# A change to a kernel

A Trainium2 kernel in raw Bass. Each change is traced through the code before it is run; then its result is given, and at the end why.

## The inputs

From the reference program:

~~~python
kernel_name = 'mk_conv_attn_hybrid_d4_conv_nchw512_r4_bdd4ac'
~~~

The reference program's inputs, by name, type and shape:

~~~text
x: float32 [2, 128, 16, 16]
L0_conv_wq: float32 [16, 128]
L0_conv_bq: float32 [16]
L0_conv_wk: float32 [16, 128]
L0_conv_bk: float32 [16]
L0_conv_wv: float32 [128, 128]
L0_conv_bv: float32 [128]
L0_conv_gamma_pos: float32 [1]
L0_conv_gamma_chan: float32 [1]
L0_conv_alpha: float32 [1]
L0_conv_beta: float32 [1]
L1_conv_weight: float32 [128, 128, 3, 3]
L1_conv_bias: float32 [128]
L1_conv_mask_weight: float32 [128]
L1_conv_filter: float32 [128, 1]
L2_attn_W_Q: float32 [128, 128]
L2_attn_b_Q: float32 [128]
L2_attn_W_K: float32 [128, 128]
L2_attn_b_K: float32 [128]
L2_attn_W_V: float32 [128, 128]
L2_attn_b_V: float32 [128]
L2_attn_W_O: float32 [128, 128]
L2_attn_b_O: float32 [128]
L2_ffn_Wr: float32 [8, 128]
L2_ffn_br: float32 [8]
L2_ffn_W1: float32 [8, 128, 256]
L2_ffn_b1: float32 [8, 256]
L2_ffn_W2: float32 [8, 256, 128]
L2_ffn_b2: float32 [8, 128]
L3_attn_l_in_w: float32 [384, 128]
L3_attn_l_in_b: float32 [384]
L3_attn_l_out_w: float32 [128, 128]
L3_attn_l_out_b: float32 [128]
L3_attn_g_in_w: float32 [384, 128]
L3_attn_g_in_b: float32 [384]
L3_attn_g_out_w: float32 [128, 128]
L3_attn_g_out_b: float32 [128]
L3_attn_ffn_w1: float32 [512, 128]
L3_attn_ffn_b1: float32 [512]
L3_attn_ffn_w2: float32 [128, 512]
L3_attn_ffn_b2: float32 [128]
L3_attn_ln1_g: float32 [128]
L3_attn_ln1_b: float32 [128]
L3_attn_ln2_g: float32 [128]
L3_attn_ln2_b: float32 [128]
L3_ffn_gate_w: float32 [128, 16]
L3_ffn_routing_bias: float32 [16]
L3_ffn_w1: float32 [16, 128, 1365]
L3_ffn_w2: float32 [16, 128, 1365]
L3_ffn_w3: float32 [16, 1365, 128]
L3_ffn_sw1: float32 [128, 1365]
L3_ffn_sw2: float32 [128, 1365]
L3_ffn_sw3: float32 [1365, 128]
~~~

## The kernel

This version passes the check below. Parts that the changes do not touch are left out, as marked.

~~~python
from contextlib import ExitStack
import concourse.bass as bass
from concourse import mybir
F32 = mybir.dt.float32
BF16 = mybir.dt.bfloat16
F32R = mybir.dt.float32r
ALU = mybir.AluOpType
ACT = mybir.ActivationFunctionType
AX = mybir.AxisListType
C = 128
B = 2
SIDE = 16
PIX = SIDE * SIDE
N = B * PIX
NT = N // 128
C8 = C // 8
GROUP = 4
HEADS, HD = 8, 16
# ... lines 19 to 21 left out
E3, K3, H3 = 16, 4, 1365
HT = -(-H3 // 128)
H_LAST = H3 - (HT - 1) * 128
H_PAD = HT * 128
SLOTS = 128
HALF = SLOTS // 2
BLOCKS = -(-N // HALF)
STREAMS = {(0, 0): (0, 7, 8, 15), (1, 0): (14, 9, 6, 1), (0, 1): (13, 10, 5, 2), (1, 1): (3, 4, 11, 12)}
RUN = E3 // len(STREAMS)
MIN_PAIRS = 7
MAX_PAIRS = 20
NI = MAX_PAIRS + 2
STEPS3 = 2 * NI
ROW_ID, ROW_WEIGHT, ROW_EXPERT, ROW_W = C, C + 1, C + 1 + K3, C + 1 + 2 * K3
# ... lines 36 to 71 left out
EDGE_Q, EDGE_K = 2 * WINDOW, 4 * WINDOW
EDGE = EDGE_Q * HEADS
ROWS4 = 4
# ... lines 75 to 81 stand in the diff
PAIRS = [(0, 1), (2, 3)]
# ... lines 83 to 90 stand in the diff
        def sem(name):
            if name not in sems:
                sems[name] = ctx.enter_context(nc.semaphore(name))
            return sems[name]
        def sb(name, shape, dt=F32):
            return ctx.enter_context(nc.sbuf_tensor(name, shape, dt))
# ... lines 97 to 116 left out
        bank = [ctx.enter_context(nc.psum_tensor(f"bank{i}", [128, 512], F32)) for i in range(8)]
# ... lines 118 to 136 left out
        ident = sb("ident", [128, 128])
# ... lines 138 to 154 left out
        blank = sb("blank", [128, ROW_W])
        earlier_bf = sb("earlier_bf", [128, 128], BF16)
        ones_bf = sb("ones_bf", [128, 128], BF16)
        slot_no = sb("slot_no", [128, (BLOCKS + 1) * HALF])
# ... lines 159 to 196 left out
        token_rows = sb("token_rows", [128, NT, ROW_W])
# ... lines 198 to 205 left out
        nothing = sb("nothing", [1, 1])
# ... lines 207 to 219 left out
        qmax = sb("qmax", [128, NT * HEADS])
# ... lines 221 to 223 left out
        rd2 = sb("rd2", [128, NT * HEADS])
# ... lines 225 to 238 left out
        q3 = [[room("keys", [128, N]) for half in range(2)] for s in "gl"]
        k3 = [[room("keys", [128, N]) for half in range(2)] for s in "gl"]
        vg = late("early", [128, NT, HEADS, 32])
        vl = late("early", [128, B * len(WINDOWS), HEADS, 32])
        q_edge = sb("q_edge", [128, HALVES, B, EDGE_Q, HEADS])
        nmax_edge = sb("nmax_edge", [128, B])
        p_edge = sb("p_edge", [128, B, EDGE_K])
        p_edgeT = sb("p_edgeT", [128, B, EDGE])
        nmax3 = late("early", [128, NT, HALVES, 128])
# ... lines 248 to 254 stand in the diff
        m3 = sb("m3", [128, NT])
        NS = len(STREAMS)
        e3 = sb("e3", [128, NT, K3])
        s3 = sb("s3", [128, NT])
        lgm3 = sb("lgm3", [128, NT, K3])
        best = sb("best", [128, NT, 8])
        best_at = sb("best_at", [128, NT, 8], mybir.dt.uint32)
        best_no = token_rows[:, :, ROW_EXPERT:ROW_EXPERT + K3]
        same = room("mixture", [128, NT, K3, E3])
# ... lines 264 to 269 stand in the diff
        chosen_no = sb("chosen_no", [128, NT * K3])
        row_base = sb("row_base", [128, NT * K3])
        row_no = sb("row_no", [128, NT * K3], mybir.dt.int32)
        halves = sb("halves", [128, E3])
        keys3 = sb("keys3", [128, E3])
        keys_left = sb("keys_left", [128, E3])
# ... lines 276 to 287 left out
        plan_int = sb("plan_int", [1, 2, 2, NI, 2], mybir.dt.int32)
# ... lines 289 to 298 left out
        slot_rows = sb("slot_rows", [128, 2, ROW_W])
        spread = sb("spread", [128, 2, N], F32R)
# ... lines 301 to 307 left out
        def _(sp):
# ... lines 309 to 326 left out
            def load_down(p, x, a3):
# ... lines 328 to 330 left out
                sp.dma_start(w3[p][x][0:H_LAST, HT - 1, :], a3[full:H3, :]).then_inc(sem(f"down_in{p}{x}"), 16)
# ... lines 332 to 338 left out
            def expert(k, x):
                return sp.value_load(plan_int[0:1, 0, x, :, :].rearrange("a i l -> a (i l)")[:, bass.ds(k, 1)],
                                     min_val=0, max_val=E3 - 1)
            def is_other(k, x):
                return sp.value_load(plan_int[0:1, 1, x, :, :].rearrange("a i l -> a (i l)")[:, bass.ds(k, 1)],
                                     min_val=0, max_val=1)
# ... lines 345 to 353 left out
            sp.wait_ge(sem("sb_mm"), HT)
# ... lines 355 to 361 left out
            def load_step(p, k):
# ... lines 363 to 366 left out
                for x in range(2):
                    with sp.If(other[x] > 0):
                        load_up(p, x, *up_weights(e[x]))
                    with sp.If(other[x] < 1):
                        sp.sem_inc(sem(f"up_in{p}{x}"), 32)
                sp.wait_ge(sem("down_mm"), k + 1)
                sp.sem_inc(sem("down_seen"), 1)
                for x in range(2):
                    with sp.If(other[x] > 0):
# ... lines 376 to 381 stand in the diff
                load_step(1, 2 * i)
                load_step(0, 2 * i + 1)
            single = sp.value_load(pairs_int[0:1, 1:2], min_val=0, max_val=1)
# ... lines 385 to 392 left out
        def _(pool):
# ... lines 394 to 397 left out
            def make(ins):
                made[0] += 1
                ins.then_inc(sem("pool_step"), 1)
                pool.wait_ge(sem("pool_step"), made[0])
# ... lines 402 to 433 left out
            make(select(edge_band[:], [[-HEADS, EDGE_K]], 2 * WINDOW * HEADS, 1, ALU.is_ge, MASKED))
            make(nc.gpsimd.tensor_copy(ident_bf[:], ident[:]))
            make(nc.gpsimd.memset(earlier_bf[:], 1.0))
            make(select(earlier_bf[:], [[1, 128]], -1, -1, ALU.is_ge, 0.0))
            make(nc.gpsimd.iota(slot_no[:], pattern=[[1, (BLOCKS + 1) * HALF]], base=0, channel_multiplier=0,
                                allow_small_or_imprecise_dtypes=True))
# ... lines 440 to 447 stand in the diff
            make(nc.gpsimd.memset(order[:], 0.0))
            for (x, l), ranks in STREAMS.items():
                for j, r in enumerate(ranks):
                    to = (2 * x + l) * RUN + j
                    make(nc.gpsimd.memset(order[:, to, r:r + 1], 1.0))
            pool.sem_inc(sem("masks_made"), 1)
# ... lines 454 to 460 left out
            make(nc.gpsimd.memset(vg[:, :, :, HD:HD + 1], 1.0))
            make(nc.gpsimd.memset(vl[:, :, :, HD:HD + 1], 1.0))
            pool.sem_inc(sem("values_made"), 1)
            pool.wait_ge(sem("plan_ready"), 1)
# ... lines 465 to 470 stand in the diff
            for t in range(NT):
                for c in range(K3):
# ... lines 473 to 481 stand in the diff
            tr = nc.tensor.transpose
            def keep_warm(b, products):
                for _ in range(products):
                    mm(bank[b][:, :], ones_bf[:], ones_bf[:].unsqueeze(1).broadcast_to([128, 4, 128]),
                       start=True, stop=True)
            pe.sem_inc(sem("expert2_mm"), CREDIT)
            pe.sem_inc(sem("down_mm"), 1)
            pe.sem_inc(sem("scatter_mm"), 1)
            pe.sem_inc(sem("b3_mm"), len(GROUPS))
# ... lines 491 to 564 left out
            def ln_transpose(k, b, spare):
                keep_warm(spare, WARM_NORM[k])
                for t in range(NT):
                    pe.wait_ge(sem("y_ready"), NT * turn_of(k) + t + 1)
                    tr(bank[b + t // 2][:, 128 * (t % 2):128 * (t % 2) + 128], y[k][:, t, :], ident[:]).then_inc(sem("yT_mm"), 1)
# ... lines 570 to 609 left out
            for t in range(NT):
                last = tr(bank[3][:, 128 * t:128 * t + 128], eq[:, t, :], ident[:])
            last.then_inc(sem("eqT_mm"), 1)
            pe.wait_ge(sem("eqT_ready"), 1)
            pe.wait_ge(sem("kv_ready"), 2)
            for t in range(NT):
                last = mm(bank[4][:, HEADS * t:HEADS * t + HEADS], eqT[:, 128 * t:128 * t + 128], ksum[:, t // 2, :],
                          start=True, stop=True)
            last.then_inc(sem("den2_mm"), 1)
            for b in range(B):
                last = mm(bank[6][:, PIX * b:PIX * b + PIX], kv[:, b, :], eqT[:, PIX * b:PIX * b + PIX],
                          start=True, stop=True)
            last.then_inc(sem("num2_mm"), 1)
            pe.wait_ge(sem("rden2_ready"), 1)
            for t in range(NT):
                last = mm(bank[7][:, 128 * t:128 * t + 128],
                          rden2[:, t, :, :].rearrange("p h c -> p (h c)"), ident[:],
                          start=True, stop=True)
            last.then_inc(sem("spread2_mm"), 1)
# ... lines 629 to 707 left out
            def add_band(to):
                mm(to[:, :], ident_bf[:], band[:].unsqueeze(1).broadcast_to([128, 4, 128]), start=True, stop=False,
                   skip_group_check=True)
            def score(to, s, half, r, one, other, n, first):
                rows4 = slice(32 * r, 32 * r + 32)
                return mm(to, one[s][half][rows4, first[0]:first[0] + 128], other[s][half][rows4, first[1]:first[1] + n],
# ... lines 714 to 723 stand in the diff
                        if v == 0:
# ... lines 725 to 754 stand in the diff
                if kind == "g":
                    for half in range(HALVES):
                        for r in tiles:
                            last = score(to[r][:, PIX * half:PIX * half + PIX], 0, half, r, k3, q3, PIX, (at + 128 * j, at))
                else:
                    for r in tiles:
                        add_band(to[r])
                    for t in range(2):
                        for half in range(HALVES):
                            for r in tiles:
                                part = 128 * (2 * t + half)
                                last = score(to[r][:, part:part + 128], 1, half, r, k3, q3, 128, (at + 128 * t, at + 128 * t))
                last.then_inc(sem("scoreT_mm"), len(tiles) // 2)
            def edge_scores():
                pe.wait_ge(sem("q_edge_ready"), 1)
                pe.wait_ge(sem("qk3_ready"), 6)
                for b in range(B):
                    start = b * PIX + WINDOWS[1][0]
                    to = bank[7][0:EDGE, EDGE_K * b:EDGE_K * b + EDGE_K]
# ... lines 774 to 778 left out
            def turn_edges():
                pe.wait_ge(sem("edge3_ready"), B)
                for b in range(B):
                    last = tr(bank[7][0:EDGE_K, 128 + EDGE * b:128 + EDGE * b + EDGE], p_edge[0:EDGE, b, :],
                              ident[0:EDGE, 0:EDGE])
                last.then_inc(sem("edge3_mm"), 1)
            def attend_global(u):
# ... lines 786 to 793 stand in the diff
                        last = mm(bank[4 + n][r:r + 32, a * PIX:a * PIX + PIX], vg[:, 2 * b + j, 4 * a + i, :],
                                  p3[:, u % 2, i, PIX * a:PIX * a + PIX], start=(j == 0 and a == 0), stop=(j == 1),
                                  tile_position=(0, r), skip_group_check=True)
                last.then_inc(sem("attend3"), 1)
            def attend_local(u, a):
                _, b, _ = UNITS[u]
# ... lines 800 to 806 stand in the diff
                    for i in range(ROWS4):
                        r, h = 32 * i, 4 * a + i
                        if w == 1:
                            keys, p = slice(0, EDGE_K), p_edgeT[0:EDGE_K, b, :].rearrange("p (q h) -> p q h", h=HEADS)[:, :, h]
                        else:
                            part = 128 * (w + a) - start
                            keys, p = slice(0, 128), p3[:, u % 2, i, part + first:part + end]
# ... lines 814 to 842 stand in the diff
                    pe.wait_ge(sem("ob3_ready"), 2 * s + b + 1 + (half if b and s else 0))
                    for t in range(2):
                        last = mm(to[:, 128 * t:128 * t + 128], ob3[:, b, s, half, 128 * t:128 * t + 128],
# ... lines 846 to 857 left out
            for pair in PAIRS:
                maximum_scores(2, pair)
            global_values()
            edge_scores()
            for pair in PAIRS:
# ... lines 863 to 904 stand in the diff
            for f in range(FT):
# ... lines 906 to 937 left out
            def places():
                pe.wait_ge(sem("chosen_ready"), 1)
                flat = chosen_bf[:].rearrange("p t e -> p (t e)")
                mm(bank[6][:, 0:NT * E3], earlier_bf[:], flat, start=True, stop=False, skip_group_check=True)
                for t in range(NT - 1):
                    mm(bank[6][:, E3 * (t + 1):E3 * NT].rearrange("p (t e) -> p t e", e=E3), ones_bf[:],
                       chosen_bf[:, t, :].unsqueeze(1).broadcast_to([128, NT - 1 - t, E3]),
                       start=False, stop=False, skip_group_check=True)
                for t in range(NT):
# ... lines 947 to 952 stand in the diff
            def scatter(p):
                mm(bank[7][:, :], ye_hi[:, p, :], spread[:, p, :], start=False, stop=False, skip_group_check=True)
                return mm(bank[7][:, :], ye_lo[:, p, :], spread[:, p, :], start=False, stop=False, skip_group_check=True)
# ... lines 956 to 968 stand in the diff
            shared_down(HT - 1).then_inc(sem("down_mm"), 1)
            def compute(p, k, uses, last_step=False):
# ... lines 971 to 974 left out
                for g, (t0, t1) in enumerate(GROUPS):
                    slot = (3 * (1 - p) + g) % 2
                    pe.wait_ge(sem("he_ready"), 3 * k + g + 1)
                    for w, b, name in ((w1, slot, "a3_mm"), (w2, 2 + slot, "b3_mm")):
                        for t in range(t0, t1):
                            for x in range(2):
                                to = SLOTS * (t - t0) + HALF * x
# ... lines 982 to 1017 left out
        def _(act):
# ... lines 1019 to 1022 left out
            act.sem_inc(sem("h2_ready"), 2 * CREDIT)
            def copy(dst, src):
                return nc.scalar.activation(dst, src, ACT.Copy)
# ... lines 1026 to 1029 left out
            copy(x0T[:].rearrange("p t c -> p (t c)"), bank[3][:, :]).then_inc(sem("x0T_ready"), 1)
# ... lines 1031 to 1040 left out
            for b in range(B):
                act.wait_ge(sem("p0T_mm"), b + 1)
                copy(p0T[:, b, :, :].rearrange("p t n -> p (t n)"), bank[b][:, :]).then_inc(sem("p0T_ready"), 1)
# ... lines 1044 to 1067 left out
            for b in range(B):
                act.wait_ge(sem("knmax_ready"), 1)
                nc.scalar.activation(ek[:, b, :], bank[0][:, PIX * b:PIX * b + PIX], ACT.Exp, bias=knmax[:, b:b + 1],
                                     accum_out=sek[:, b:b + 1]).then_inc(sem("ek_ready"), 1)
            act.wait_ge(sem("ekT_mm"), 1)
            copy(ekT[:].rearrange("p t c -> p (t c)"), bank[3][:, :]).then_inc(sem("ekT_ready"), 1)
            act.wait_ge(sem("qs_ready"), 1)
            nc.scalar.activation(eq[:].rearrange("p t c -> p (t c)"), qs[:].rearrange("p g c -> p (g c)"), ACT.Exp)\
                .then_inc(sem("eq_ready"), 1)
            act.wait_ge(sem("eqT_mm"), 1)
            copy(eqT[:], bank[3][:, :]).then_inc(sem("eqT_ready"), 1)
            act.wait_ge(sem("num2_mm"), 1)
            copy(num2[:], bank[6][:, :]).then_inc(sem("num2_ready"), 1)
            deviation(LN_FFN2)
            ln_copy(LN_FFN2, 4)
            act.wait_ge(sem("logits_ready"), 1)
            nc.scalar.activation(e2[:], lg2[:], ACT.Exp).then_inc(sem("exps_ready"), 1)
# ... lines 1085 to 1096 left out
            copy(comb2T[:], bank[0][0:E2, :]).then_inc(sem("comb2T_ready"), 1)
# ... lines 1098 to 1107 left out
            for half in range(HALVES):
                act.wait_ge(sem("k3_mm"), HALVES + half + 1)
# ... lines 1110 to 1117 left out
            copy(p_edgeT[0:EDGE_K, :, :].rearrange("p b n -> p (b n)"), bank[7][0:EDGE_K, 128:128 + B * EDGE])\
                .then_inc(sem("edge3_ready"), 1)
            for u in range(len(UNITS)):
                if u >= 2:
                    act.wait_ge(sem("attend3"), ATTENDED[u - 2])
# ... lines 1123 to 1134 stand in the diff
                act.wait_ge(sem("ff3_mm"), f + 1)
                nc.scalar.activation(hf3[:, f, :], bank[1 + f][:, :], ACT.Relu, bias=c3("ffn_b1")[:, f:f + 1])\
# ... lines 1137 to 1168 left out
        def _(dve):
            tt = nc.vector.tensor_tensor
            ts = nc.vector.tensor_scalar
            stt = nc.vector.scalar_tensor_tensor
# ... lines 1173 to 1176 left out
            def settle(ins=None):
                if ins is not None:
                    note(ins)
                dve.wait_ge(sem("dve_step"), done[0])
            def flat(x):
                return x.rearrange("p a b -> p (a b)")
            dve.sem_inc(sem("y2_added"), CREDIT)
            dve.sem_inc(sem("he_ready"), CREDIT)
            dve.sem_inc(sem("ye_ready"), 1)
            dve.sem_inc(sem("spread_ready"), 1)
# ... lines 1187 to 1193 left out
            ts(k0[:], bank[1][0:C8, :], cc("bk")[0:C8, :], None, ALU.add).then_inc(sem("k0_ready"), 1)
# ... lines 1195 to 1205 left out
            for b in range(B):
# ... lines 1207 to 1209 left out
                for t in range(2):
                    ts(p0[:, b, t, :], p0[:, b, t, :], sum0[:, b, t:t + 1], None, ALU.mult).then_inc(sem("p0_ready"), 2)
# ... lines 1212 to 1214 left out
            for b in range(B):
                ts(pc[:, b, :], pc[:, b, :], sumc[:, b:b + 1], None, ALU.mult).then_inc(sem("pc_ready"), 1)
# ... lines 1217 to 1224 left out
            dve.sem_inc(sem("moments_ready"), 1)
# ... lines 1226 to 1239 left out
            ts(gvar[:], bank[1][:, 0:B], EPS, None, ALU.add).then_inc(sem("gvar_ready"), 1)
# ... lines 1241 to 1270 left out
            for b in range(B):
# ... lines 1272 to 1274 left out
                ts(pad[:, b, 1:1 + SIDE, 1:1 + SIDE], mask[:, b, :, :], 0.0, None, ALU.max).then_inc(sem("pad_ready"), 1)
# ... lines 1276 to 1324 left out
            ts(knmax[:], kmax[:], -1.0, None, ALU.mult).then_inc(sem("knmax_ready"), 1)
            settle(ts(kq[:], kmax[:], ca("bK"), ca("bQ"), ALU.add, ALU.add))
            dve.wait_ge(sem("ident_made"), 1)
            for b in range(B):
                ts(kqb[:, b, :], ones[:], kq[:, b:b + 1], None, ALU.mult).then_inc(sem("kqb_ready"), 1)
            dve.wait_ge(sem("v2_mm"), 1)
            tt(v2[:], bank[2][:, :].rearrange("p (t c) -> p t c", t=NT), row("bV", NT), ALU.add).then_inc(sem("v2_ready"), 1)
            dve.wait_ge(sem("q2_mm"), 1)
            settle(nc.vector.tensor_reduce(qmax[:], bank[1][:, :].rearrange("p (g c) -> p g c", c=HD), AX.X, ALU.max))
            tt(qs[:], bank[1][:, :].rearrange("p (g c) -> p g c", c=HD),
               qmax[:].unsqueeze(2).broadcast_to([128, NT * HEADS, HD]), ALU.subtract).then_inc(sem("qs_ready"), 1)
            dve.wait_ge(sem("masks_made"), 1)
            dve.wait_ge(sem("l3_in"), 16)
            settle(nc.vector.tensor_reduce(one_row[:], den_row[:], AX.X, ALU.add))
            for s in range(2):
                settle(stt(key_bias[:, 2 * s:2 * s + 2], one_row[:].broadcast_to([128, 2]), HD ** 0.5,
                           c3("gl"[s] + "_bk"), ALU.mult, ALU.add))
            ts(key_bias_scaled[:], key_bias[:, 2:4], HD ** -0.5, None, ALU.mult).then_inc(sem("key_bias_made"), 1)
            dve.wait_ge(sem("ek_ready"), B)
            for b in range(B):
                last = ts(ksum[:, b, :], head_mask[:], sek[:, b:b + 1], None, ALU.mult)
            last.then_inc(sem("kv_ready"), 1)
            dve.wait_ge(sem("kv_mm"), 1)
            tt(kv[:], bank[5][:, 0:B * C].rearrange("p (b c) -> p b c", b=B),
               head_block[:].unsqueeze(1).broadcast_to([128, B, C]), ALU.mult).then_inc(sem("kv_ready"), 1)
            dve.wait_ge(sem("t2_ready"), 1)
            note(tt(t2[:], t2[:], row("bO", NT), ALU.add))
            dve.wait_ge(sem("den2_mm"), 1)
            settle(nc.vector.reciprocal(rd2[:], bank[4][:, 0:NT * HEADS]))
            nc.vector.tensor_copy(rden2[:].rearrange("p t h c -> p (t h) c"),
                                  rd2[:].unsqueeze(2).broadcast_to([128, NT * HEADS, HD])).then_inc(sem("rden2_ready"), 1)
            dve.wait_ge(sem("spread2_mm"), 1)
            dve.wait_ge(sem("num2_ready"), 1)
            for b in range(B):
                part = slice(PIX * b, PIX * b + PIX)
                tt(heads2[:, part], bank[7][:, part], num2[:, part], ALU.mult).then_inc(sem("heads2_ready"), 1)
# ... lines 1361 to 1367 left out
            def tiles(x, n):
# ... lines 1369 to 1389 left out
            stt(comb2[:], rank2[:], 2.0, pr2[:], ALU.is_lt, ALU.mult).then_inc(sem("comb2_ready"), 1)
# ... lines 1391 to 1394 left out
            with dve.Fori(0, E2 // STEPS2) as i:
                for p in range(STEPS2):
# ... lines 1397 to 1404 left out
                    dve.sem_inc(sem("y2_added"), 1)
# ... lines 1406 to 1418 left out
            def global_values():
                dve.wait_ge(sem("vg_mm"), 1)
                values(vg[:, :, :, 0:HD], bank[4][:, :], "g", NT).then_inc(sem("v3_ready"), 1)
# ... lines 1422 to 1431 left out
            def local_values(b):
                nw = len(WINDOWS)
                dve.wait_ge(sem("vl_mm"), 1)
                values(vl[:, nw * b:nw * b + nw, :, 0:HD], bank[5 + b][:, 0:nw * C], "l", nw).then_inc(sem("v3_ready"), 1)
            def largest(v, tiles=range(ROWS4)):
# ... lines 1437 to 1484 stand in the diff
                found = bank[3 if b else 7][:, 0:PIX]
                settle(tt(flat(own), found, flat(own), ALU.add))
            dve.wait_ge(sem("values_made"), 1)
# ... lines 1488 to 1497 left out
            largest(4)
            largest(5)
# ... lines 1500 to 1520 stand in the diff
            settle(tt(u3[:], y[LN_MID3][:], row("ffn_b2", NT), ALU.add))
            note(tt(t4[:], t4[:], row("ln2_b", NT), ALU.add))
# ... lines 1523 to 1537 left out
            def choose_experts():
# ... lines 1539 to 1546 left out
                nc.vector.tensor_copy(chosen_bf[:], chosen[:]).then_inc(sem("chosen_ready"), 1)
            def shared(t):
                dve.wait_ge(sem("sb_mm"), t + 1)
                dve.wait_ge(sem("s_silu"), t + 1)
                if t >= 3:
                    dve.wait_ge(sem("shared_down"), t - 2)
                tt(hs[:, t % 3, :], bank[2 + t % 2][:, :], silu[:, t % 2, :], ALU.mult).then_inc(sem("hs_ready"), 1)
            def weigh():
                dve.wait_ge(sem("exps_ready"), 2)
                settle(nc.vector.tensor_reduce(s3[:], e3[:], AX.X, ALU.add))
                settle(nc.vector.reciprocal(s3[:], s3[:]))
                note(tt(token_rows[:, :, ROW_WEIGHT:ROW_WEIGHT + K3], e3[:],
                        s3[:].unsqueeze(2).broadcast_to([128, NT, K3]), ALU.mult))
            def find_places():
# ... lines 1561 to 1569 stand in the diff
                settle(tt(in_run[:], chosen_no[:].unsqueeze(2).broadcast_to([128, NT * K3, NS * RUN]),
                          flat(run_expert[:]).unsqueeze(1).broadcast_to([128, NT * K3, NS * RUN]), ALU.is_equal))
                settle(tt(in_run[:], in_run[:], flat(run_base[:]).unsqueeze(1).broadcast_to([128, NT * K3, NS * RUN]),
# ... lines 1573 to 1601 left out
            def plan_experts():
# ... lines 1603 to 1609 left out
                dve.sem_inc(sem("plan_ready"), 1)
            def count_pairs():
                for x in range(2):
                    part = slice(HALF * x, HALF * x + HALF)
# ... lines 1614 to 1618 left out
                dve.sem_inc(sem("pairs_ready"), 1)
            def copy_tokens(p, k, first=False):
# ... lines 1621 to 1623 left out
                nc.vector.tensor_copy(xe[:, p, :], bank[4][:, 0:SLOTS])
                stt(slot_weights[:], slot_rows[:, p, ROW_EXPERT:ROW_EXPERT + K3], slot_expert[:, bass.ds(k, 1)],
                    slot_rows[:, p, ROW_WEIGHT:ROW_WEIGHT + K3], ALU.is_equal, ALU.mult,
# ... lines 1627 to 1633 stand in the diff
                for g, (t0, t1) in enumerate(GROUPS):
                    slot = (3 * (1 - p) + g) % 2
                    n = SLOTS * (t1 - t0)
# ... lines 1637 to 1654 left out
            shared(2)
            plan_experts()
            find_places()
            shared(3)
# ... lines 1659 to 1666 stand in the diff
                multiply(1, 2 * i)
                multiply(0, 2 * i + 1)
            single = dve.value_load(pairs_int[0:1, 1:2], min_val=0, max_val=1)
# ... lines 1670 to 1731 left out
def kernel(**inputs):
# ... lines 1733 to 1739 left out
    sorted_rows = nc.dram_tensor("sorted_rows", (STEPS3, SLOTS, ROW_W), F32, kind="Internal").ap()
# ... lines 1741 to 1743 left out
~~~

## The check

Each version is built for the chip and then run in the instruction-level simulator with its race detector on. The run must end, and the outputs must be finite and agree with the reference within bounds. A version can fail by a data race, a semaphore race, a deadlock, NaN or inf, wrong values, a read of memory that it has not written, or a refusal by the build. The simulator fills memory that was never written with NaN and refuses most reads of bytes that still belong to an earlier tile. The race detector takes semaphore waits and drains, with what follows from them, as order. Queue order serves between TensorE's matmuls and transposes, except in the row-tile case below; on another engine it does not order a compute instruction's write after an earlier compute instruction's read, whatever the distance. It also counts as data races, when nothing orders them, two engines on one PSUM bank and 32-partition quadrant, reads included; two matmuls from different row tiles of one tiling mode into one bank and quadrant; and two Pool instructions in which different Q7 cores both read or both write the same 16 partitions, the cores being counted from each operand's start partition. A wait on an engine's compute instruction covers its earlier compute instructions. Most reads of SBUF or PSUM bytes last written under another tensor's name are refused, padding included.

## Change 1, to the kernel above

~~~diff
--- before.py
+++ after.py
@@ -75,7 +75,8 @@
 HALVES = 2
 MAXIMA = [("g", b, t) for b in range(B) for t in range(2)] + [("l", b, None) for b in range(B)]
 UNITS = [("g", b, j) for b in range(B) for j in range(2)] + [("l", b, None) for b in range(B)]
-UNIT_BANKS = [(0, 1, 2, 3), (0, 1, 2, 3), (0, 1, 2, 3), (6, 7, 0, 1), (2, 3, 6, 7), (0, 1, 2, 3)]
+UNIT_BANKS = [(6, 7, 0, 1), (2, 3, 6, 7), (0, 1, 2, 3), (6, 7, 0, 1), (2, 3, 6, 7), (0, 1, 2, 3)]
+MAXIMA_BANKS = [(0, 1, 2, 3)] * 4 + [(4, 5, 6, 7), (0, 1, 2, 3)]
 OUTPUT = [0, 0, 1, 1, 2, 3]
 ATTENDED = [1, 2, 3, 4, 6, 8]
 OUTPUT_ENDS = [2, 4, 6, 8]
@@ -83,8 +84,8 @@
 def exp_before(u, r):
     before = [ROWS4 * v + q + 1 for v in range(u) for q in range(ROWS4) if UNIT_BANKS[v][q] == UNIT_BANKS[u][r]]
     return before[-1] if before else None
-BESIDE_BANK = {("denominators", 0): 4, ("spread", 0): 4, ("denominators", 1): 5, ("spread", 1): 5, ("denominators", 2): 4,
-             ("spread", 2): 6}
+def maximum_before(bank):
+    return max(ROWS4 * v + r + 1 for v, banks in enumerate(MAXIMA_BANKS) for r, n in enumerate(banks) if n == bank)
 def build(nc, x_in, conv_w, taps_w, att_w, experts2_w, b2_w, l3_w, rows_w, sw1_in, sw2_in, sw3_in, w1_in, w2_in, w3_in, sorted_rows, out):
     with ExitStack() as ctx:
         sems = {}
@@ -248,7 +249,6 @@
         p3 = room("keys", [128, 2, ROWS4, 512])
         o3 = late("early", [128, 2, 512])
         rd3 = sb("rd3", [128, 16])
-        rd3_wide = sb("rd3_wide", [128, 4, 4, 32])
         ob3 = late("early", [128, B, 2, 2, PIX])
         hf3 = room("keys", [128, FT, N])
         lg3 = sb("lg3", [128, NT, E3])
@@ -264,6 +264,8 @@
         chosen = sb("chosen", [128, NT, E3])
         chosen_bf = sb("chosen_bf", [128, NT, E3], BF16)
         place = sb("place", [128, NT, K3])
+        place_of = sb("place_of", [128, NT, E3])
+        pick = sb("pick", [128, 2, NT, SLOTS])
         place_blocks = sb("place_blocks", [128, NT, K3])
         run_base = sb("run_base", [128, NS, RUN])
         in_run = room("mixture", [128, NT * K3, NS * RUN])
@@ -376,6 +378,7 @@
                         load_down(p, x, down_weights(e[x]))
                     with sp.If(other[x] < 1):
                         sp.sem_inc(sem(f"down_in{p}{x}"), 32)
+            sp.wait_ge(sem("rows_sorted"), 16 * NT * K3)
             sp.wait_ge(sem("pairs_ready"), 1)
             n_pairs = sp.value_load(pairs_int[0:1, 0:1], min_val=MIN_PAIRS, max_val=MAX_PAIRS)
             with sp.Fori(1, n_pairs) as i:
@@ -440,8 +443,7 @@
             make(nc.gpsimd.iota(minus_expert[:], pattern=[[-1, E3]], base=0, channel_multiplier=0,
                                 allow_small_or_imprecise_dtypes=True))
             make(nc.gpsimd.memset(blank[:], 0.0))
-            make(nc.gpsimd.memset(blank[:, ROW_ID:ROW_ID + 1], -1.0))
-            make(nc.gpsimd.iota(token_rows[:, :, ROW_ID:ROW_ID + 1], pattern=[[128, NT], [0, 1]], base=0,
+            make(nc.gpsimd.iota(token_rows[:, :, ROW_ID:ROW_ID + 1], pattern=[[128, NT], [0, 1]], base=1,
                                 channel_multiplier=1, allow_small_or_imprecise_dtypes=True))
             make(nc.gpsimd.iota(stream_at[:], pattern=[[HALF, 2], [SLOTS, 2], [0, RUN]], base=0, channel_multiplier=0,
                                 allow_small_or_imprecise_dtypes=True))
@@ -465,6 +467,7 @@
             for x in range(2):
                 make(nc.gpsimd.memset(w1[1][x][:, H3:H_PAD], 0.0))
                 make(nc.gpsimd.memset(w2[1][x][:, H3:H_PAD], 0.0))
+            pool.sem_inc(sem("values_made"), 1)
             pool.wait_ge(sem("rows_blank"), 16)
             pool.wait_ge(sem("row_no_ready"), 1)
             every_row = sorted_rows.rearrange("k p w -> (k p) w")
@@ -473,9 +476,6 @@
                     at = t * K3 + c
                     nc.gpsimd.indirect_dma_start(every_row, bass.IndirectOffsetOnAxis(ap=row_no[:, at:at + 1], axis=0),
                                                  token_rows[:, t, :], None).then_inc(sem("rows_sorted"), 16)
-            pool.wait_ge(sem("rows_sorted"), 16 * NT * K3)
-            for k in range(2):
-                nc.gpsimd.dma_start(slot_rows[:, 1 - k, :], sorted_rows[k, :, :]).then_inc(sem("first_rows_in"), 16)
         @block.tensor
         def _(pe):
             mm = nc.tensor.matmul
@@ -714,10 +714,11 @@
                           start=(s == 0), stop=True, tile_position=(32 * r, 0), skip_group_check=True)
             def maximum_scores(v, tiles):
                 kind, b, t = MAXIMA[v]
+                to = [bank[n] for n in MAXIMA_BANKS[v]]
                 if v and kind == "g":
                     pe.wait_ge(sem("nmax3_ready"), ROWS4 * (v - 1) + tiles[-1] + 1)
                 if v == len(MAXIMA) - 1:
-                    pe.wait_ge(sem("nmax3_ready"), ROWS4 * (v - 1) + tiles[-1] + 1)
+                    pe.wait_ge(sem("q_less_max"), 2)
                 at = b * PIX
                 if kind == "g":
                     for half in range(HALVES):
@@ -725,30 +726,34 @@
                             pe.wait_ge(sem("k3_ready"), half + 1)
                             pe.wait_ge(sem("qk3_ready"), half + 1)
                         for r in tiles:
-                            last = score(bank[r][:, PIX * half:PIX * half + PIX], 0, half, r, q3, k3, PIX,
+                            last = score(to[r][:, PIX * half:PIX * half + PIX], 0, half, r, q3, k3, PIX,
                                          (at + 128 * t, at))
                 else:
                     for r in tiles:
-                        add_band(bank[4 + r])
+                        add_band(to[r])
                     for t in range(2):
                         for half in range(HALVES):
                             for r in tiles:
                                 part = 128 * (2 * t + half)
-                                last = score(bank[4 + r][:, part:part + 128], 1, half, r, q3, k3, 128,
+                                last = score(to[r][:, part:part + 128], 1, half, r, q3, k3, 128,
                                              (at + 128 * t, at + 128 * t))
                 last.then_inc(sem("score3_mm"), len(tiles) // 2)
-            def turn_maxima(s):
-                pe.wait_ge(sem("nmax3_ready"), ROWS4 * (2 * B if s == 0 else len(MAXIMA)))
-                for half in range(HALVES):
-                    for t in range(NT):
-                        last = tr(bank[6 * s + half][:, 128 * t:128 * t + 128], nmax3[:, t, half, :], ident[:])
-                    last.then_inc(sem("maxT_mm"), 1)
+            def turn_maxima(s, half):
+                if half == 0:
+                    pe.wait_ge(sem("nmax3_ready"), ROWS4 * (2 * B if s == 0 else len(MAXIMA)))
+                elif s:
+                    pe.wait_ge(sem("q_less_max"), 3)
+                for t in range(NT):
+                    last = tr(bank[5 if s else half][:, 128 * t:128 * t + 128], nmax3[:, t, half, :], ident[:])
+                last.then_inc(sem("maxT_mm"), 1)
             def turned_scores(u, tiles):
                 kind, b, j = UNITS[u]
                 s = "gl".index(kind)
-                pe.wait_ge(sem("q_less_max"), 4 if s or 6 in UNIT_BANKS[u] else 2)
-                exped = [n for n in (exp_before(u, r) for r in tiles) if n is not None]
-                if exped:
+                pe.wait_ge(sem("q_less_max"), 4 if s else 2)
+                exped = [exp_before(u, r) for r in tiles]
+                if None in exped:
+                    pe.wait_ge(sem("nmax3_ready"), max(maximum_before(UNIT_BANKS[u][r]) for r in tiles))
+                else:
                     pe.wait_ge(sem("exp3"), max(exped))
                 to = [bank[n] for n in UNIT_BANKS[u]]
                 at = b * PIX
@@ -786,8 +791,10 @@
                 _, b, j = UNITS[u]
                 n = OUTPUT[u]
                 pe.wait_ge(sem("exp3"), ROWS4 * u + ROWS4)
-                if n < 2 and j == 0:
-                    pe.wait_ge(sem("nmax3_ready"), ROWS4 * len(MAXIMA))
+                if j == 0:
+                    pe.wait_ge(sem("nmax3_ready"), maximum_before(4 + n))
+                if n == 1 and j == 0:
+                    pe.wait_ge(sem("q_less_max"), 4)
                 for a in range(HALVES):
                     for i in range(ROWS4):
                         r = 32 * i
@@ -800,7 +807,7 @@
                 n = OUTPUT[u]
                 if a == 0:
                     pe.wait_ge(sem("exp3"), ROWS4 * u + ROWS4)
-                    pe.wait_ge(sem("ob3_ready"), n - 1)
+                    pe.wait_ge(sem("output_taken"), n - 1)
                     pe.wait_ge(sem("edge3_ready"), B + 1)
                 to = bank[4 + n % 2]
                 for w, (start, first, end) in enumerate(WINDOWS):
@@ -814,29 +821,6 @@
                         last = mm(to[r:r + 32, a * PIX + first:a * PIX + end], vl[keys, b * len(WINDOWS) + w, h, :], p,
                                   start=True, stop=True, tile_position=(0, r))
                 last.then_inc(sem("attend3"), 1)
-            def denominators(n):
-                pe.wait_ge(sem("o3_copied"), n + 1)
-                for q in range(4):
-                    last = tr(bank[BESIDE_BANK["denominators", n]][:, 128 * q:128 * q + 128],
-                              o3[:, n % 2, 128 * q:128 * q + 128], ident[:])
-                last.then_inc(sem("den3_mm"), 1)
-            def spread_quotients(n):
-                pe.wait_ge(sem("rd3_ready"), n + 1)
-                for q in range(4):
-                    last = tr(bank[BESIDE_BANK["spread", n]][:, 128 * q:128 * q + 128],
-                              rd3_wide[:, q, :, :].rearrange("p j c -> p (j c)"), ident[:])
-                last.then_inc(sem("spread3_mm"), 1)
-            def last_denominators(half):
-                pe.wait_ge(sem("o3_copied"), 4 + half)
-                for q in (2 * half, 2 * half + 1):
-                    last = tr(bank[1 + half][:, 128 * q:128 * q + 128], o3[:, 1, 128 * q:128 * q + 128], ident[:])
-                last.then_inc(sem("den3_mm"), 1)
-            def last_spread(half):
-                pe.wait_ge(sem("rd3_ready"), 4 + half)
-                for q in (2 * half, 2 * half + 1):
-                    last = tr(bank[1 + half][:, 128 * q:128 * q + 128],
-                              rd3_wide[:, q, :, :].rearrange("p j c -> p (j c)"), ident[:])
-                last.then_inc(sem("spread3_mm"), 1)
             def project(b, s, halves=range(2)):
                 to = bank[3 if b else 7][:, 0:PIX]
                 for half in halves:
@@ -863,42 +847,33 @@
                 maximum_scores(3, pair)
             local_values()
             turn_edges()
-            turn_maxima(0)
+            for half in range(HALVES):
+                turn_maxima(0, half)
             pe.wait_ge(sem("v3_ready"), 3)
             pe.wait_ge(sem("edge3_ready"), B + 1)
-            maximum_scores(4, range(ROWS4))
-            turned_scores(0, range(ROWS4))
-            for pair in PAIRS:
-                maximum_scores(5, pair)
-                turned_scores(1, pair)
+            for v in (4, 5):
+                maximum_scores(v, range(ROWS4))
+            for u in range(2):
+                for pair in PAIRS:
+                    turned_scores(u, pair)
             attend_global(0)
-            turn_maxima(1)
-            for pair in PAIRS:
-                turned_scores(2, pair)
+            turn_maxima(1, 0)
+            turned_scores(2, range(ROWS4))
             attend_global(1)
+            turn_maxima(1, 1)
             turned_scores(3, range(ROWS4))
             attend_global(2)
-            denominators(0)
             turned_scores(4, range(ROWS4))
-            spread_quotients(0)
             attend_global(3)
             turned_scores(5, range(ROWS4))
-            denominators(1)
-            attend_local(4, 0)
-            attend_local(4, 1)
-            spread_quotients(1)
-            denominators(2)
+            for a in range(HALVES):
+                attend_local(4, a)
             attend_local(5, 0)
             project(0, 0)
-            spread_quotients(2)
-            last_denominators(0)
             attend_local(5, 1)
             project(1, 0)
-            last_spread(0)
-            last_denominators(1)
             project(0, 1)
             project(1, 1, halves=(0,))
-            last_spread(1)
             keep_warm(6, WARM_DIVIDE)
             project(1, 1, halves=(1,))
             ln_transpose(LN_MID3, 5, spare=0)
@@ -947,6 +922,12 @@
                     last = mm(bank[6][:, E3 * NT:E3 * NT + E3], ones_bf[:], chosen_bf[:, t, :],
                               start=False, stop=(t == NT - 1), skip_group_check=True)
                 last.then_inc(sem("places_mm"), 1)
+            def gather_first(k):
+                pe.wait_ge(sem("pick_ready"), 2 * k + 2)
+                for t in range(NT):
+                    last = mm(bank[5 + k][:, 0:ROW_W], pick[:, k, t, :], token_rows[:, t, :], start=(t == 0),
+                              stop=(t == NT - 1))
+                last.then_inc(sem("first_rows_mm"), 1)
             def turn_rows(p, k, uses):
                 pe.wait_ge(sem(f"rows_in{p}"), 16 * uses)
                 tr(bank[4][:, 0:SLOTS], slot_rows[:, p, 0:C], ident[:]).then_inc(sem("xe_mm"), 1)
@@ -956,13 +937,17 @@
             for t in range(HT):
                 shared_up(t)
                 if t == 1:
+                    places()
                     for q in range(NT):
                         mm(bank[7][:, 128 * q:128 * q + 128], t5[:, q, :], ident[:], start=(q == 0), stop=False,
                            skip_group_check=True)
-                    places()
+                if t == HT - 1:
+                    for k in range(2):
+                        gather_first(k)
                 if t >= 1:
                     shared_down(t - 1).then_inc(sem("shared_down"), 1)
-            pe.wait_ge(sem("first_rows_in"), 32)
+            pe.wait_ge(sem("values_made"), 2)
+            pe.wait_ge(sem("first_rows_in"), 2)
             for p in range(2):
                 pe.sem_inc(sem(f"rows_in{p}"), 16)
             turn_rows(1, 0, 1)
@@ -1123,12 +1108,6 @@
                 for r in range(ROWS4):
                     act.wait_ge(sem("scoreT_mm"), 2 * u + r // 2 + 1)
                     nc.scalar.activation(p3[:, u % 2, r, :], bank[UNIT_BANKS[u][r]][:, :], ACT.Exp).then_inc(sem("exp3"), 1)
-            for half in range(2):
-                part = slice(PIX * half, PIX * half + PIX)
-                act.wait_ge(sem("attend3"), OUTPUT_ENDS[3] - 1 + half)
-                if half == 0:
-                    act.wait_ge(sem("ob3_ready"), 2)
-                copy(o3[:, 1, part], bank[5][:, part]).then_inc(sem("o3_copied"), 1)
             deviation(LN_MID3)
             ln_copy(LN_MID3, 5)
             for f in range(FT):
@@ -1437,48 +1416,33 @@
                 kind, b, t = MAXIMA[v]
                 for r in tiles:
                     dve.wait_ge(sem("score3_mm"), 2 * v + r // 2 + 1)
-                    to = 32 * r + HD
+                    to, scored = 32 * r + HD, bank[MAXIMA_BANKS[v][r]]
                     if kind == "g":
-                        out, src = nmax3[:, 2 * b + t, :, to], bank[r][:, :].rearrange("p (h n) -> p h n", h=HALVES)
+                        out, src = nmax3[:, 2 * b + t, :, to], scored[:, :].rearrange("p (h n) -> p h n", h=HALVES)
                     else:
                         out = nmax3[:, 2 * b:2 * b + 2, :, to]
-                        src = bank[4 + r][:, :].rearrange("p (t h n) -> p t h n", t=2, h=HALVES)
+                        src = scored[:, :].rearrange("p (t h n) -> p t h n", t=2, h=HALVES)
                     nc.vector.tensor_reduce(out, src, AX.X, ALU.max, negate=True).then_inc(sem("nmax3_ready"), 1)
             def subtract_maxima(s):
                 for half in range(HALVES):
                     dve.wait_ge(sem("maxT_mm"), 2 * s + half + 1)
-                    tt(q3[s][half][:], q3[s][half][:], bank[6 * s + half][:, :], ALU.add).then_inc(sem("q_less_max"), 1)
+                    tt(q3[s][half][:], q3[s][half][:], bank[5 if s else half][:, :], ALU.add).then_inc(sem("q_less_max"), 1)
             def largest_at_edges():
                 dve.wait_ge(sem("edge3_mm"), 1)
                 nc.vector.tensor_reduce(nmax_edge[0:EDGE, :], bank[7][0:EDGE, 0:B * EDGE_K].rearrange("p (b n) -> p b n", b=B),
                                         AX.X, ALU.max, negate=True).then_inc(sem("edge_max"), 1)
-            def copy_out(n):
-                dve.wait_ge(sem("attend3"), OUTPUT_ENDS[n])
-                nc.vector.tensor_copy(o3[:, n % 2, :], bank[4 + n % 2][:, :]).then_inc(sem("o3_copied"), 1)
-            def invert(n):
-                dve.wait_ge(sem("den3_mm"), n + 1)
-                if n:
-                    dve.wait_ge(sem("spread3_mm"), n)
-                turned = bank[BESIDE_BANK["denominators", n]][:, :].rearrange("p (q c) -> p q c", c=32)[:, :, HD]
-                settle(nc.vector.reciprocal(rd3[:], turned))
-                nc.vector.tensor_copy(rd3_wide[:].rearrange("p q j c -> p (q j) c"),
-                                      rd3[:].unsqueeze(2).broadcast_to([128, 16, 32])).then_inc(sem("rd3_ready"), 1)
-            def divide(n):
-                dve.wait_ge(sem("spread3_mm"), n + 1)
-                tt(ob3[:, n % 2, n // 2, :, :].rearrange("p h q -> p (h q)"), bank[BESIDE_BANK["spread", n]][:, :],
-                   o3[:, n % 2, :], ALU.mult).then_inc(sem("ob3_ready"), 1)
-            def last_invert(half):
-                cols = slice(8 * half, 8 * half + 8)
-                dve.wait_ge(sem("den3_mm"), 4 + half)
-                dve.wait_ge(sem("spread3_mm"), 3)
-                turned = bank[1 + half][:, PIX * half:PIX * half + PIX].rearrange("p (q c) -> p q c", c=32)[:, :, HD]
-                settle(nc.vector.reciprocal(rd3[:, cols], turned))
-                nc.vector.tensor_copy(rd3_wide[:, 2 * half:2 * half + 2, :, :].rearrange("p q j c -> p (q j) c"),
-                                      rd3[:, cols].unsqueeze(2).broadcast_to([128, 8, 32])).then_inc(sem("rd3_ready"), 1)
-            def last_divide(half):
-                part = slice(PIX * half, PIX * half + PIX)
-                dve.wait_ge(sem("spread3_mm"), 4 + half)
-                tt(ob3[:, 1, 1, half, :], bank[1 + half][:, part], o3[:, 1, part], ALU.mult).then_inc(sem("ob3_ready"), 1)
+            def divide(n, part=slice(0, 512)):
+                last_half = part.start // PIX if n == 3 else 0
+                cols = part.stop - part.start
+                dve.wait_ge(sem("attend3"), OUTPUT_ENDS[n] if n < 3 else OUTPUT_ENDS[2] + 1 + last_half)
+                turned = o3[:, n % 2, part]
+                nc.vector.transpose(turned, bank[4 + n % 2][:, part]).then_inc(sem("output_taken"), 1)
+                dve.wait_ge(sem("output_taken"), n + 1 + last_half)
+                by_head = turned.rearrange("p (q c) -> p q c", c=32)
+                settle(nc.vector.reciprocal(rd3[:, 0:cols // 32], by_head[:, :, HD]))
+                settle(tt(by_head, by_head, rd3[:, 0:cols // 32].unsqueeze(2).broadcast_to([128, cols // 32, 32]), ALU.mult))
+                nc.vector.transpose(ob3[:, n % 2, n // 2, :, :].rearrange("p h q -> p (h q)")[:, part], turned)\
+                    .then_inc(sem("ob3_ready"), 1)
             def add_attention(b):
                 own = u3[:, 2 * b:2 * b + 2, :]
                 dve.wait_ge(sem("att3_mm"), b + 1)
@@ -1500,21 +1464,12 @@
             subtract_maxima(1)
             settle(tt(u3[:], y[LN_ATT3][:], row("g_out_b", NT), ALU.add))
             note(tt(u3[:], u3[:], row("l_out_b", NT), ALU.add))
-            copy_out(0)
-            invert(0)
-            divide(0)
-            copy_out(1)
-            invert(1)
-            copy_out(2)
-            divide(1)
-            invert(2)
-            last_invert(0)
-            divide(2)
-            last_divide(0)
+            for n in range(3):
+                divide(n)
+            divide(3, slice(0, PIX))
             add_attention(0)
-            last_invert(1)
             measure(LN_MID3, tiles_of(u3), range(NT // B), gain=row("ln1_g"))
-            last_divide(1)
+            divide(3, slice(PIX, 2 * PIX))
             add_attention(1)
             normalise(LN_MID3, tiles_of(u3), gain=row("ln1_g"), shift=lambda t: row("ln1_b"), measured=NT // B)
             dve.wait_ge(sem("y_ready"), NT * turn_of(LN_MID3) + NT)
@@ -1561,9 +1516,19 @@
                 settle(tt(same[:], same[:], bank[6][:, 0:NT * E3].rearrange("p (t e) -> p t e", e=E3).unsqueeze(2)
                           .broadcast_to([128, NT, K3, E3]), ALU.mult))
                 settle(nc.vector.tensor_reduce(place[:], same[:], AX.X, ALU.add))
+                settle(stt(place_of[:], bank[6][:, 0:NT * E3].rearrange("p (t e) -> p t e", e=E3), 1.0, chosen[:],
+                           ALU.add, ALU.mult))
+                settle(ts(place_of[:], place_of[:], -1.0, None, ALU.add))
                 settle(ts(place_blocks[:], place[:], 1.0 / HALF, (1 - HALF) / (2.0 * HALF), ALU.mult, ALU.add))
                 settle(ts(place_blocks[:], place_blocks[:], ROUND, ROUND, ALU.add, ALU.subtract))
                 note(stt(place[:], place_blocks[:], float(2 * SLOTS - HALF), place[:], ALU.mult, ALU.add))
+            def choose_first(k, x):
+                e = dve.value_load(plan_int[0:1, 0, x, 0, k:k + 1], min_val=0, max_val=E3 - 1)
+                tt(pick[:, k, :, HALF * x:HALF * x + HALF], slot_no[:, 0:HALF].unsqueeze(1).broadcast_to([128, NT, HALF]),
+                   place_of[:, :, bass.ds(e, 1)].broadcast_to([128, NT, HALF]), ALU.is_equal).then_inc(sem("pick_ready"), 1)
+            def copy_first(k):
+                dve.wait_ge(sem("first_rows_mm"), k + 1)
+                nc.vector.tensor_copy(slot_rows[:, 1 - k, :], bank[5 + k][:, 0:ROW_W]).then_inc(sem("first_rows_in"), 1)
             def find_rows():
                 settle(tt(run_base[:], run_end[:], run_halves[:], ALU.subtract))
                 settle(stt(run_base[:], run_base[:], float(2 * SLOTS), stream_at[:], ALU.mult, ALU.add))
@@ -1627,7 +1592,7 @@
                     accum_out=slot_weight[:, p:p + 1]).then_inc(sem("xe_ready"), 1)
             def spread_slots(p, k):
                 dve.wait_ge(sem("scatter_mm"), k + 1)
-                ts(spread[:, p, :], slot_no[:, 0:N], slot_rows[:, p, ROW_ID:ROW_ID + 1], None, ALU.is_equal)\
+                ts(spread[:, p, :], slot_no[:, 1:N + 1], slot_rows[:, p, ROW_ID:ROW_ID + 1], None, ALU.is_equal)\
                     .then_inc(sem("spread_ready"), 1)
             def multiply(p, k, last_step=False):
                 dve.wait_ge(sem("down_mm"), k + 1)
@@ -1659,8 +1624,14 @@
             find_rows()
             shared(4)
             count_pairs()
-            for t in range(5, HT):
-                shared(t)
+            for k in range(2):
+                for x in range(2):
+                    shared(5 + 2 * k + x)
+                    choose_first(k, x)
+            shared(9)
+            for k in range(2):
+                copy_first(k)
+            shared(10)
             copy_tokens(1, 0, first=True)
             n_pairs = dve.value_load(pairs_int[0:1, 0:1], min_val=MIN_PAIRS, max_val=MAX_PAIRS)
             with dve.Fori(0, n_pairs) as i:
~~~

### Trace

1. Hunks in order.
- `UNIT_BANKS` units 0 and 1 move to (6,7,0,1) and (2,3,6,7); `MAXIMA_BANKS` is new.
- `maximum_before` replaces `BESIDE_BANK`.
- `rd3_wide` goes; `place_of` and `pick` (4 KiB per partition) arrive.
- SP gains a wait on `rows_sorted`.
- `ROW_ID` starts at 1; `blank` is all zero.
- Pool adds a second `values_made` increment and loses the first-row DMAs.
- `maximum_scores`, `turn_maxima`, `turned_scores` and the attend functions get new banks and waits.
- The PE divide helpers go and the PE order changes.
- `gather_first` writes banks 5 and 6; `places()` moves up; PE waits `values_made` 2 and `first_rows_in` 2.
- The ACT copy into `o3` goes.
- DVE: new `divide` by 32×32 transposes, `place_of`, `choose_first`, `copy_first`, `slot_no[:, 1:N + 1]`.

2. Values. `nmax3_ready` reaches 4v+r+1. `maximum_before` gives 21, 22, 23, 24 for banks 0 to 3 and 17, 18, 19, 20 for banks 4 to 7. `exp_before`: u=0 all None; u=1 None, None, 1, 2; u=2 3, 4, 5, 6; u=3 7, 8, 9, 10; u=4 11, 12, 13, 14; u=5 15, 16, 17, 18.

3. Maximum 5 writes banks 0 to 3. Are the earlier readers done? `turn_maxima(0, 0)` waits `nmax3_ready` 16, covering `largest(3)`. `subtract_maxima(0)` reads banks 0 and 1, and `pe.wait_ge(sem("q_less_max"), 2)` covers both. The call of `subtract_maxima(0)` lies in left-out lines just ahead of `largest(4)`. `score3_mm` gains 2 for each of v=4 and v=5, reaching 10 and 12, which meets the waits 9, 10 and 11, 12.

4. Turned scores. u=0 pair (0,1) into banks 6, 7 waits 20; pair (2,3) into banks 0, 1 waits 22; u=1 pair (0,1) into banks 2, 3 waits 24; pair (2,3) into banks 6, 7 waits `exp3` 2. Are matmuls of different row tiles ordered in one bank? Bank 6 held tile 2 of maximum 4 and now takes tile 0; the DVE increment 20 follows `score3_mm`, so the chain closes it. For u≥2 the `exp3` wait follows `scoreT_mm` of the earlier writer. `p3[:, u % 2]` reuse is held by `act.wait_ge(sem("attend3"), ATTENDED[u - 2])`.

5. Bank 5 sequence. `largest(4)` reads it (18). `turn_maxima(1, 0)` waits 24, then writes. `subtract_maxima(1)` half 0 reads and raises `q_less_max` to 3; `turn_maxima(1, 1)` waits 3. `attend_global(2)` has n=1, j=0 and waits `q_less_max` 4 before writing bank 5. `maxT_mm` still counts 1 to 4. No cycle: DVE runs `largest(5)`, then `subtract_maxima(1)`, and each PE producer precedes its dependent wait.

6. `divide`. Waits on `attend3`: 2, 4, 6, then 7 and 8. `output_taken` counts 1 to 5 and each self-wait `n + 1 + last_half` matches. `attend_local(4, 0)` (n=2) waits `output_taken` 1 before overwriting bank 4; `attend_local(5, 0)` (n=3) waits 2 before bank 5. `ob3_ready` counts 1 to 5; `project` waits 1, 2, 3, then 4 and 5. `o3[:, 0]` is rewritten in `divide(2)` after the last transpose of `divide(0)` read it; the settles of `divide(1)` are waits on later DVE instructions, which cover it. `rd3` reuse is covered by the settle on the multiply. Values: after the block transpose, column 16 of each 32-block holds the denominator of query 32·block+partition, so the reciprocal and the transpose back give the same quotient as before.

7. Bank 5 during `divide(3, slice(0, PIX))`. Its first access is `nc.vector.transpose(turned, bank[4 + n % 2][:, part])`, reading `bank[5][:, 0:256]` on all 128 partitions after `attend3` 7. PE then issues `project(0, 0)` and `attend_local(5, 1)`, whose matmuls write `to[r:r + 32, a * PIX + first:a * PIX + end]` with `to = bank[5]`, a=1, in all four quadrants. Does anything order these? The waits of `attend_local` stand under `if a == 0:`, so a=1 has none. `project(0, 0)` waits only `ob3_ready` 1, raised by `divide(0)`. So the PE write does not follow the DVE read. The read waits for 7, not 8, so it does not follow the write either.

8. How did the old code separate them? It issued `last_denominators(0)` before `attend_local(5, 1)`, with `pe.wait_ge(sem("o3_copied"), 4 + half)`, which followed the ACT copy of the first half of bank 5. That block is removed with its wait, and no wait on `output_taken` 4 replaces it. The Trainium skill, "PSUM — Partial Sum Buffer", states that two engines on one bank and quadrant collide even at disjoint columns. The columns 0:256 and 256:512 share bank 5. This pair is unordered on every schedule: a PSUM bank conflict between VectorE and TensorE.

9. Later bank 5 use. The second-half read (after 8) precedes `ob3_ready` 5, which `project(1, 1, halves=(1,))` waits for before `ln_transpose(LN_MID3, 5, ...)`; that one is closed.

10. First-row gather. `pick_ready` counts 1 to 4, waited as 2 and 4. `bank[6]` is overwritten by `gather_first(1)` after DVE read it in `find_places`; `pick_ready` 4 comes from later DVE instructions and covers those reads. `ROW_W` is 137 columns, inside a bank. DVE order `shared(9)`, `copy_first`, `shared(10)` against PE `shared_up(10)`, `gather_first`, `shared_down(9)` holds no cycle: `shared(9)` needs `shared_down` 7 only. `place_of` is (place+1)·chosen−1, so unchosen tokens get −1 and match no slot; empty slots gather id 0, which `slot_no[:, 1:N + 1]` never equals. `slot_no` has 9·64 = 576 columns, above 513. Whether `choose_first`'s `value_load` of `plan_int` follows a settle is in left-out lines.

11. Removed Pool waits. `rows_sorted` now guards SP's loop; `values_made` 2 replaces the order from the weight-padding memsets to PE. The second increment follows `plan_ready`, which DVE raises after its own wait on value 1, so that wait is unambiguous.

12. Build legality. `nc.vector.transpose` reads one PSUM input and writes SBUF in fp32, with both dimensions multiples of 32; whether the builder takes a PSUM source is not stated in the Trainium skill. The SBUF total cannot be formed; net growth is about 2.3 KiB per partition.

13. Weighing. The bank, count and value checks close except step 7 and 8. The unordered DVE read of bank 5 against `attend_local(5, 1)` is present on every schedule and comes before the expert stage. A build refusal of the transpose or of space remains possible but is not shown by the printed lines. The expected first failure is a data race on bank 5.

Verdict before the run: it fails with a data race (chance of passing: 5 in 100).

### Result

The version failed with a data race.

~~~text
PsumBankConflict: PSUM bank conflict (core 0): DVE READ(bank5) and the earlier PE WRITE(bank5) both use PSUM bank 5, partitions 0-31, and nothing orders them: the earlier instruction is PE instruction #554 and engine DVE is only synchronized with PE instructions through #549.
Prior Instruction I-1549 :  PE Matmult out=[dt.float32@bank5_set+256:[[512, 32], [1, 123]]] in=[dt.float32@shared_room_set+6272:[[13312, 128], [1, 123]], dt.float32@late_room_set+3968:[[8704, 128], [1, 32]]] start_tensor_calc=True stop_tensor_calc=True tile_size=(128, 32) tile_position=(0, 0) 
Current Instruction I-3174 : DVE StreamTranspose wait:S[attend3]>=7 out=[dt.float32@late_room_set+6144:[[8704, 128], [1, 256]]] in=[dt.float32@bank5_set:[[512, 128], [1, 256]]]  update:S[output_taken]++1
Prior Instruction Traceback:
  File
~~~

## Trying a fix

Steps 7 and 8 found this fault. The DVE StreamTranspose with `attend3` >= 7 is the read in `divide(3, slice(0, PIX))`; PE #554, writing bank 5 from column 256, belongs to `attend_local(5, 1)`. That call must wait for `output_taken` 4, replacing the removed `o3_copied` order.

~~~diff
--- before.py
+++ after.py
@@ -810,4 +810,6 @@
                     pe.wait_ge(sem("output_taken"), n - 1)
                     pe.wait_ge(sem("edge3_ready"), B + 1)
+                elif n == 3:
+                    pe.wait_ge(sem("output_taken"), n + 1)
                 to = bank[4 + n % 2]
                 for w, (start, first, end) in enumerate(WINDOWS):
~~~

The fourth `output_taken` increment is the half-0 transpose itself, so PE writes half 1 of bank 5 only after that read. It needs only `attend3` 7, raised by `attend_local(5, 0)` earlier in the PE queue, so no cycle arises. Unit 4 needs nothing, since `divide(2)` waits for both halves. Space is unchanged. The remaining risk is a fault hidden in the untested expert stage: `choose_first`, the gathers in banks 5 and 6, or left-out waits there. Chance of passing: 77 in 100.

The patched version passed the check.

The patch cures the fault: the second-half matmuls of `attend_local(5, 1)` now follow the DVE read of the first half of bank 5. It gives up the overlap of that read with those matmuls, which one bank cannot allow in the same quadrants, and keeps the rest of the change. The expert-stage risk named in the forecast did not show in this run. The patched version was not run on a chip.

## Why change 1 failed

The rule is in the check and in the Trainium skill, "PSUM — Partial Sum Buffer": two engines on one bank and 32-partition quadrant collide even at disjoint columns. Before the change, `pe.wait_ge(sem("o3_copied"), 4 + half)` in `last_denominators(0)` held the second-half matmuls behind the ACT copy of the first half. On a chip an overlap in time raises `PSUM_COLLISION` and mostly gives the reader wrong data (not run).

The trace in hindsight. The forecast before the first run was right, and steps 7 and 8 decided it. Step 10 says "`shared(9)` needs `shared_down` 7 only"; it also waits `sb_mm` 10 and `s_silu` 10. Step 6 says "query 32·block+partition"; the transpose is per 32×32 block, so it is the partition modulo 32, with the blocks counted within each 256-column half; the quadrant and the half together give the head (`4 * a + i`). Neither affects the outcome. The runs settle step 12's doubts for the build: the PSUM-source transpose and the space were accepted. Step 3 (position of `subtract_maxima(0)`, `score3_mm` at 8 before v=4) and step 10 (`shared_up`, `plan_int`) rested on left-out lines; the patched version passed with them unchanged.

To carry over. When a change deletes a block of PE code, list the waits that go with it and check which later matmuls they held back. Where one engine reads half of a PSUM bank while PE fills the other half in the same quadrants, a wait or a second bank is needed, since disjoint columns do not separate them.
